# A change to a kernel

A Trainium2 kernel in raw Bass. Each change is traced through the code before it is run; then its result is given, and at the end why.

## The inputs

From the reference program:

~~~python
kernel_name = 'mk_conv_preact_d4_conv_nchw32_r4_824ed0'
~~~

The reference program's inputs, by name, type and shape:

~~~text
x: float32 [16, 32, 64, 64]
L0_conv_weights_r: float32 [4, 32, 32, 8, 16]
L0_conv_weights_i: float32 [4, 32, 32, 8, 16]
L1_conv_gain: float32 [1, 6]
L2_conv_weight: float32 [32, 32, 5, 5]
L3_conv_weights: float32 [32, 32, 64, 64]
~~~

## The kernel

This version passes the check below. Parts that the changes do not touch are left out, as marked.

~~~python
from contextlib import ExitStack
import numpy as np
import concourse.bass as bass
from concourse import mybir
F32 = mybir.dt.float32
F16 = mybir.dt.float16
I32 = mybir.dt.int32
ALU = mybir.AluOpType
ACT = mybir.ActivationFunctionType
AX = mybir.AxisListType
B, C, N = 16, 32, 64
P = 128
Q = B * C // P
IB = P // C
PIX = N * N
CH = 512
NCH = PIX // CH
ROWS = CH // N
SLOT = N // 2
# ... lines 20 to 27 left out
PS = 8
NB = 6
KS = 5
HN = N // 2
# ... lines 32 to 34 left out
START = 32
# ... lines 36 to 42 left out
    def two(m, k=2):
# ... lines 44 to 66 left out
    for half in range(2):
# ... lines 68 to 122 left out
class Program:
    def __init__(self, nc, ctx, ins, out):
        self.nc, self.ins, self.out, self.names = nc, ins, out, set()
        self.ctx = ctx
        self.X = self.sb(ctx, "X", [P, Q, PIX])
        self.ident = self.sb(ctx, "ident", [P, P])
# ... lines 129 to 131 left out
        self.st = self.sb(ctx, "st", [P, Q, 2])
# ... lines 133 to 135 left out
        self.rstd = self.sb(ctx, "rstd", [P, Q])
        self.shift = self.sb(ctx, "shift", [P, Q])
        self.eps = self.sb(ctx, "eps", [P, 2])
        self.banks = ctx.enter_context(nc.psum_tensor("bank", [P, 8, CH], F32))
# ... lines 140 to 145 left out
    def sb(self, ctx, name, shape, dt=F32):
        return ctx.enter_context(self.nc.sbuf_tensor(name, shape, dt))
    def sem(self, name):
        assert name not in self.names
        self.names.add(name)
        return self.ctx.enter_context(self.nc.semaphore(name))
# ... lines 152 to 154 left out
    def chunk_stats(self, dve, q, c, step):
        dve.sem_inc(self.pace, 1)
        dve.bn_stats(self.bn[:, c, :], self.X[:, q, c * CH:(c + 1) * CH]).then_inc(step, 1)
    def group_stats(self, dve, q, step):
        at = (NCH + 2) * q
        dve.wait_ge(step, at + NCH)
        dve.sem_inc(self.pace, 1)
        dve.bn_aggr(self.mv[:], self.bn[:].rearrange("p a b -> p (a b)")).then_inc(step, 1)
        dve.wait_ge(step, at + NCH + 1)
        dve.tensor_copy(self.st[:, q, 0:1], self.mv[:, 0:1])
        dve.scalar_tensor_tensor(self.st[:, q, 1:2], self.mv[:, 0:1], self.mv[:, 0:1], self.mv[:, 1:2],
                                 ALU.mult, ALU.add).then_inc(step, 1)
        dve.wait_ge(step, at + NCH + 2)
    def stats_stage(self, name, loads=(), copies=()):
        summed, read, deviation, done = (self.sem(f"{name}_{x}") for x in ("sum", "var", "dev", "norm"))
# ... lines 170 to 202 left out
    def normalise(self, act, dst, q, c, ready, patches=False):
        to, of = dst[:, c * CH:(c + 1) * CH], self.X[:, q, c * CH:(c + 1) * CH]
        if patches:
            to = to.rearrange("p (a y x) -> p a y x", a=PS, x=PS)
            of = of.rearrange("p (y a x) -> p a y x", y=PS, x=PS)
        act.activation(to, of, ACT.Identity,
                       scale=self.rstd[:, bass.ds(q, 1)], bias=self.shift[:, bass.ds(q, 1)]).then_inc(ready, 1)
def kernel_spectra_stage(pr, loads, filt):
    nc, ps = pr.nc, pr.psum
# ... lines 212 to 215 left out
    turned, rows_read = pr.sem("ks_turned"), pr.sem("ks_rows_read")
    made, made_read = pr.sem("ks_made"), pr.sem("ks_made_read")
    stored, step, eps = pr.kf_stored, pr.sem("ks_step"), pr.sem("ks_eps")
    x_groups = pr.ins["x"].rearrange("(q b) c h w -> q (b c) (h w)", b=IB)
    with ExitStack() as ctx:
        spec = [pr.sb(ctx, f"ks_spec{p}", [P, QUADS, 2, IB, N]) for p in range(2)]
        src = [pr.sb(ctx, f"ks_src{p}", [P, C // 2, 2, P]) for p in range(2)]
        rows = [pr.sb(ctx, f"ks_rows{p}", [P, 2, 2 * SLOT, C]) for p in range(2)]
        fw = pr.sb(ctx, "ks_fw", [P, N])
        fh, fh0 = (pr.sb(ctx, f"ks_{n}", [P, 2, P]) for n in ("fh", "fh0"))
        with nc.Block() as block:
# ... lines 227 to 249 left out
            def _(pe):
# ... lines 251 to 261 left out
                def transform_columns(n, p, u):
# ... lines 263 to 266 left out
                    def product(f, m, j, part, slots, mats):
                        half, at = slice(j * N, (j + 1) * N), SLOT * part + 4 * f
                        to = (f % 2 * 2 + m) * P
# ... lines 270 to 272 left out
                    for f in (2 * u, 2 * u + 1):
                        for m, part, j in np.ndindex(2, 2, 2):
                            last = product(f, m, j, part, 4, fh)
                    if u == 0:
                        for m, part, j in np.ndindex(2, 2, 2):
                            last = product(0, m, j, part, 1, fh0)
# ... lines 279 to 342 left out
class Forward:
    AHEAD = 3
    RING = 4
    def __init__(self, pr, ctx, name, mats, slot_at, rows_by_act, normal_by):
        self.pr, self.slot_at = pr, slot_at
        self.S = len(slot_at)
# ... lines 349 to 354 left out
        self.at = {u: n for n, u in enumerate(self.units)}
        self.rows_by = ["act" if j in rows_by_act else "dve" for j in range(NCH)]
        self.normal_by = normal_by
        self.turned, self.turned_read, self.high, self.made, self.kept = (
            pr.sem(f"{name}_{n}") for n in ("turned", "turned_read", "high", "made", "kept"))
        self.ready = {e: pr.sem(f"{name}_ready_{e}") for e in ("act", "dve", "pool")}
        self.rows_read = {e: pr.sem(f"{name}_rows_read_{e}") for e in ("act", "dve")}
        self.src = pr.sb(ctx, f"{name}_src", [P, self.RING, CH])
        self.th, self.tl = (pr.sb(ctx, f"{name}_{n}", [P, self.RING, CH], F16) for n in ("th", "tl"))
        self.rows = [pr.sb(ctx, f"{name}_rows{p}", [P, N, 2, 4 * self.S]) for p in range(2)]
# ... lines 365 to 382 left out
    def products(self, pe):
        ps, width = self.pr.psum, self.fh.shape[-1]
# ... lines 385 to 388 left out
        def turn(n):
            kind, q, i = self.units[n]
            if n >= self.RING:
                pe.wait_ge(self.turned_read, n - self.RING + 1)
            if kind == 0:
                e = self.normal_by(q, i)
                pe.wait_ge(self.ready[e], self.normal_count(e, q, i))
                for k in range(4):
                    m = pe.transpose(ps[n % 4][:, k * P:(k + 1) * P],
                                     self.src[:, (NCH * q + i) % self.RING, k * P:(k + 1) * P], self.pr.ident[:])
            else:
                if i == 0:
                    for e in ("act", "dve"):
                        if e in self.rows_by:
                            pe.wait_ge(self.rows_read[e], self.rows_count(e, q, NCH - 1))
                for k in range(4):
                    m = pe.transpose(ps[n % 4][:, k * P:(k + 1) * P],
                                     self.rows[q % 2][:, :, :, self.slot_at[i][k]].rearrange("p h r -> p (h r)"),
                                     self.pr.ident[:])
            m.then_inc(self.turned, 1)
# ... lines 409 to 424 left out
        turned = 0
# ... lines 426 to 439 left out
    def normalise(self, eng, e, q, j):
        pr = self.pr
        if q >= Q or self.normal_by(q, j) != e:
            return
        self.wait_source_free(eng, q, j)
        to, of = self.src[:, (NCH * q + j) % self.RING], pr.X[:, q, j * CH:(j + 1) * CH]
        scale, shift = pr.rstd[:, q:q + 1], pr.shift[:, q:q + 1]
        if e == "act":
            m = eng.activation(to, of, ACT.Identity, scale=scale, bias=shift)
        else:
            m = eng.tensor_scalar(to, of, scale, shift, ALU.mult, ALU.add)
        m.then_inc(self.ready[e], 1)
    def high_parts(self, act, keep):
        ps, units = self.pr.psum, self.units
# ... lines 454 to 479 left out
        ps, units = self.pr.psum, self.units
# ... lines 481 to 500 left out
def l0_forward_stage(pr, filt, mats, xb, wb, w_loaded, xb_loaded, y):
    nc, ps = pr.nc, pr.psum
    negated, moved = pr.sem("f0_negated"), [pr.sem(f"f0_moved{g}") for g in range(2)]
    S = KT // 4
    with ExitStack() as ctx:
        def normal_by(q, j):
            return "dve" if j in ((0, 1) if q == 0 else (2,)) else "act" if j in ((2,) if q == 0 else (6,)) else "pool"
# ... lines 508 to 511 left out
        with nc.Block() as block:
            @block.sync
            def _(sp):
                for p in range(2):
                    sp.wait_ge(pr.kf_stored[p], START + 16 * (C // IB))
                for w in range(4):
                    for part, n in enumerate(("L0_conv_weights_r", "L0_conv_weights_i")):
                        to = (w % 2 * 2 + part) * C
                        sp.dma_start(wb[to:to + C, w // 2].rearrange("p o x y -> p (o x y)"),
                                     pr.ins[n][w].rearrange("i o x y -> i (o x y)")).then_inc(w_loaded, 16)
                for q in range(Q - 1):
# ... lines 523 to 529 left out
                    for w in range(4):
                        for part in range(2):
                            to = (w % 2 * 2 + part) * C
# ... lines 533 to 540 left out
            def last_group(eng, copy, blocks):
                eng.wait_ge(negated, S * Q)
                for w in blocks:
                    n = len(L0_BLOCKS[w])
                    for part in range(2):
                        to = (w % 2 * 2 + part) * C
# ... lines 547 to 581 left out
def l0_mix_stage(pr, filt, xb, wb, w_loaded, xb_loaded, y):
    nc, ps = pr.nc, pr.psum
# ... lines 584 to 587 left out
    with ExitStack() as ctx:
        scaled = pr.sb(ctx, "c2_scaled", [P, C, KS * KS])
        parts = [pr.sb(ctx, f"c2_part{i}", [P, C, KS * KS], F16) for i in range(2)]
        with nc.Block() as block:
            @block.tensor
            def _(pe):
                pe.wait_ge(w_loaded, 16 * 8)
                pe.wait_ge(xb_loaded, 16 * 8 * (Q - 1))
                for t in range(KT // 4):
                    for n in range(PAIR):
                        for w in range(4):
# ... lines 599 to 603 left out
                            last = pe.matmul(ps[m // 16][w * C:(w + 1) * C, m % 16 * 2 * B:(m % 16 + 1) * 2 * B],
# ... lines 605 to 634 left out
def inverse_stage(pr, name, y, slots, modes, mats, rows4, loads, copies):
    nc, ps = pr.nc, pr.psum
    K = P // 2 if 2 * modes <= P // 2 else P
    SG = slots // 4
    HG = N // rows4 // 4
    AHEAD = 3
    per = CH // (rows4 * N)
    staged, turned, turned_read = (pr.sem(f"{name}_{n}") for n in ("staged", "turned", "turned_read"))
    made, made_read, turned2, turned2_read = (pr.sem(f"{name}_{n}") for n in
                                              ("made", "made_read", "turned2", "turned2_read"))
    pixels, added, step, next_const = (pr.sem(f"{name}_{n}") for n in ("pixels", "added", "step", "next_const"))
    padded = pr.sem(f"{name}_padded")
    with ExitStack() as ctx:
        yq = pr.sb(ctx, f"{name}_yq", [P, SG, modes, 2, IB])
        cols = pr.sb(ctx, f"{name}_cols", [P, slots, IB, C])
        rows = pr.sb(ctx, f"{name}_rows", [P, N, slots, 2])
        tt = [pr.sb(ctx, f"{name}_tt{p}", [P, CH]) for p in range(4)]
        mh, mh0, mw = mats
        with nc.Block() as block:
# ... lines 654 to 675 left out
            def _(pe):
                pe.sem_inc(turned, START)
                with pe.Fori(0, Q) as q:
                    def turn(s):
                        pe.wait_ge(staged, SG * q + s + 1)
                        if s >= 4:
                            pe.wait_ge(turned_read, SG * q + s - 3)
                        pe.sem_inc(pr.pace, 1)
                        for b in range(IB):
                            m = pe.transpose(ps[s % 4][0:K, b * P:(b + 1) * P],
                                             yq[:, s].rearrange("p k r b -> p (k r) b")[:, :, b], pr.ident[:])
                        m.then_inc(turned, 1)
# ... lines 688 to 729 left out
            def _(dve):
# ... lines 731 to 733 left out
                with dve.Fori(0, Q) as q:
# ... lines 735 to 741 left out
                    dve.wait_ge(added, START + NCH * q + NCH)
# ... lines 743 to 745 left out
            def _(act):
                with act.Fori(0, Q) as q:
                    def copy_columns(s):
                        act.wait_ge(turned, START + SG * q + s + 1)
                        act.copy(cols[0:K, 4 * s:4 * s + 4].rearrange("p s b o -> p b s o"),
                                 ps[s % 4][0:K, :].rearrange("p (b s o) -> p b s o", b=IB, s=4)
                                 ).then_inc(turned_read, 1)
# ... lines 753 to 760 left out
                    for g in range(HG):
# ... lines 762 to 764 left out
                        act.copy(tt[g % 4][:], ps[g % 4][:]).then_inc(turned2_read, 1)
def l3_inverse_stage(pr, xm, mats):
    nc, ps = pr.nc, pr.psum
    SG = SLOT // 4
    turned, first, first_read, made, pixels, added, stored = (pr.sem(f"i3_{n}") for n in (
        "turned", "first", "first_read", "made", "pixels", "added", "stored"))
    turned_read, made_read = ([pr.sem(f"i3_{n}{e}") for e in range(2)] for n in ("turned_read", "made_read"))
# ... lines 772 to 775 left out
    with ExitStack() as ctx:
        cols = pr.sb(ctx, "i3_cols", [P, IB, C, Q, SLOT])
        t = xm[:].rearrange("p s k r b -> p (s k r b)").rearrange("p (r h m) -> p r h m", r=2, h=N)
        def wait_read(eng, sems, by, n):
            for e in range(2):
                if e in by[:n]:
                    eng.wait_ge(sems[e], by[:n].count(e))
        with nc.Block() as block:
            @block.sync
            def _(sp):
                for c in range(NCH):
                    for q in range(Q):
                        sp.wait_ge(added, Q * c + q + 1)
                        at = slice(c * CH, (c + 1) * CH)
                        sp.dma_start(out_groups[q][:, at], pr.X[:, q, at]).then_inc(stored, 16)
                sp.wait_ge(stored, 16 * NCH * Q)
            @block.tensor
            def _(pe):
                def turn(b):
                    for a in range(SG * b, SG * b + SG):
                        q, half = a % SG // 2, a % 2
                        if a >= 4:
                            wait_read(pe, turned_read, turned_by, a - 3)
                        for s in range(4):
                            m = pe.transpose(ps[a % 4][:, s * P:(s + 1) * P],
                                             xm[:, 4 * half + s, :, :, IB * q + b].rearrange("p k r -> p (k r)"),
                                             pr.ident[:])
                        m.then_inc(turned, 1)
                def first_slot(b):
                    wait_read(pe, turned_read, turned_by, SG * b + SG)
                    pe.matmul(ps[4 + b][:, 0:P], m0[:], cols[:, b, :, :, 0].rearrange("p o q -> p (o q)"),
                              start=True, stop=True).then_inc(first, 1)
                def columns(b):
                    pe.wait_ge(first_read, b + 1)
                    for k in range(SG * b, SG * b + SG):
                        if k < 4:
                            wait_read(pe, turned_read, turned_by, SLOT - 3 + k)
# ... lines 813 to 828 left out
                for c in range(NCH):
                    if c >= 2:
                        pe.wait_ge(added, Q * (c - 1))
# ... lines 832 to 838 left out
            def copy_turned(eng, copy, e, a):
                if turned_by[a] == e:
                    b, q, half = a // SG, a % SG // 2, a % 2
                    eng.wait_ge(turned, a + 1)
                    copy(cols[:, b, :, q, 16 * half:16 * half + 16].rearrange("p o (s k) -> p o s k", s=4),
                         ps[a % 4][:].rearrange("p (s k o) -> p o s k", s=4, k=4)).then_inc(turned_read[e], 1)
            def copy_made(eng, copy, e, k):
                if made_by[k] == e:
                    eng.wait_ge(made, k + 1)
# ... lines 848 to 850 left out
            def _(dve):
# ... lines 852 to 864 left out
                for c in range(NCH):
                    dve.wait_ge(pixels, c + 1)
                    for q in range(Q):
                        x = pr.X[:, q, c * CH:(c + 1) * CH]
                        dve.tensor_tensor(x, x, ps[4 * (c % 2) + q][:], ALU.add).then_inc(added, 1)
            @block.scalar
            def _(act):
                for a in range(SLOT):
                    copy_turned(act, act.copy, 1, a)
                for k in range(SLOT):
                    copy_made(act, act.copy, 1, k)
def l1_edge_stage(pr, means, tables, edge, mm):
    nc, ps = pr.nc, pr.psum
    window, meant = (pr.sem(f"e1_{n}") for n in ("window", "meant"))
    seq, root, picked, spread = (pr.sem(f"e1_{n}") for n in ("seq", "root", "picked", "spread"))
    zeroed = pr.sem("e1_zeroed")
    gained, mask, mats = (pr.sem(f"e1_{n}") for n in ("gained", "mask", "mats"))
    HALO = ROWS + 2
    with ExitStack() as ctx:
        wide, pick, spread_m, shift_m, shift_rows = means
        dft, same, band, high_mask = tables
        gain, mk, md = pr.sb(ctx, "e1_gain", [NB, 1]), pr.sb(ctx, "e1_mk", [P, 2]), pr.sb(ctx, "e1_md", [P, 2, P])
        wq = pr.sb(ctx, "e1_wq", [P, Q, 252])
        sh = pr.sb(ctx, "e1_sh", [P, 3])
        m = pr.sb(ctx, "e1_m", [P, HALO, N + 2])
        d = pr.sb(ctx, "e1_d", [P, HALO, N])
        v = pr.sb(ctx, "e1_v", [P, HALO, N])
        g1, g2 = pr.sb(ctx, "e1_g1", [P, ROWS, N]), pr.sb(ctx, "e1_g2", [P, ROWS, N])
        es = pr.sb(ctx, "e1_es", [P, PS])
# ... lines 894 to 899 stand in the diff
                sp.dma_start(gain[:], pr.ins["L1_conv_gain"].rearrange("a n -> n a")).then_inc(gained, 16)
            @block.scalar
# ... lines 902 to 907 stand in the diff
                order = [2 * g + k for k in range(2) for g in range(PS // 2)]
                def mean(q, s, to, of):
                    at = slice(s // 2 * 2 * B, (s // 2 + 1) * 2 * B)
                    first = 124 - s % 2 * B
                    return pe.matmul(to[at, :], wq[:, q, first:first + 2 * B], of, start=q == 0 and s in started,
                                     stop=False, skip_group_check=True)
                for q in range(Q):
                    pe.wait_ge(window, q + 1)
                    rows = pr.X[:, q, :].rearrange("p (h w) -> p h w", w=N)
                    started = (0, 2, 4, 6)
                    for s in order:
                        mean(q, s, ps[0], pr.X[:, q, s * CH:(s + 1) * CH])
                    started = (1, 2, 4, 6)
                    for s in order:
                        if s > 0:
                            mean(q, s, ps[1][:, 0:N], rows[:, ROWS * s - 1, :])
                    started = (0, 2, 4, 6)
                    for s in order:
                        if s < PS - 1:
                            last = mean(q, s, ps[6][:, 0:N], rows[:, ROWS * s + ROWS, :])
                for q in range(Q):
                    last = pe.matmul(ps[3][:, 0:1], shift_m[:, q * P:(q + 1) * P], pr.shift[:, q:q + 1],
                                     start=q == 0, stop=q == Q - 1)
                last.then_inc(meant, 1)
                pe.wait_ge(gained, 16)
                pe.matmul(ps[4][:, 0:1], band[:], gain[:], start=True, stop=True).then_inc(mask, 1)
                pe.wait_ge(mats, 4)
                pe.matmul(ps[5][:, 0:2 * P], dft[:], md[:].rearrange("p t n -> p (t n)"), start=True,
                          stop=True).then_inc(mask, 1)
                pe.wait_ge(seq, 11)
                for s in range(PS):
                    last = pe.matmul(ps[2][0:B, s * PS:(s + 1) * PS], pick[:, B * s:B * s + B], es[:],
                                     start=True, stop=True)
                last.then_inc(picked, 1)
                pe.wait_ge(seq, 18)
                for q in range(Q):
                    last = pe.matmul(ps[3][:, q * N:(q + 1) * N], spread_m[:, q * P:(q + 1) * P], eb[:],
                                     start=True, stop=True)
                last.then_inc(spread, 1)
            @block.vector
            def _(dve):
                count = [0]
                def then(ins):
                    count[0] += 1
                    ins.then_inc(seq, 1)
                    dve.wait_ge(seq, count[0])
                for q in range(Q):
                    dve.tensor_scalar(wq[:, q], wide[:, 12 - IB * q:12 - IB * q + 252], pr.rstd[:, q:q + 1], None,
                                      ALU.mult).then_inc(window, 1)
# ... lines 957 to 959 left out
                dve.tensor_scalar(sh[:], shift_rows[:], ps[3][:, 0:1], None, ALU.mult).then_inc(zeroed, 1)
                dve.wait_ge(zeroed, 3)
                dve.tensor_scalar(m[:, 1:1 + ROWS, 1:1 + N], ps[0][:].rearrange("p (h w) -> p h w", w=N),
                                  sh[:, 0:1], None, ALU.add)
                dve.tensor_scalar(m[:, 0, 1:1 + N], ps[1][:, 0:N], sh[:, 1:2], None, ALU.add)
                then(dve.tensor_scalar(m[:, HALO - 1, 1:1 + N], ps[6][:, 0:N], sh[:, 2:3], None, ALU.add))
                dve.scalar_tensor_tensor(v[:], m[:, :, 1:1 + N], 2.0, m[:, :, 0:N], ALU.mult, ALU.add)
# ... lines 967 to 969 left out
                then(dve.tensor_tensor(v[:], v[:], m[:, :, 2:2 + N], ALU.add))
                dve.wait_ge(mats, 1)
                dve.tensor_tensor(mk[:, 1:2], mk[:, 0:1], high_mask[:], ALU.mult).then_inc(mats, 1)
                then(dve.scalar_tensor_tensor(g1[:], d[:, 1:1 + ROWS], 2.0, d[:, 0:ROWS], ALU.mult, ALU.add))
                then(dve.tensor_tensor(g1[:], g1[:], d[:, 2:2 + ROWS], ALU.add))
                dve.wait_ge(mats, 2)
                for t in range(2):
                    dve.tensor_scalar(md[:, t, :], dft[:], mk[:, t:t + 1], None, ALU.mult).then_inc(mats, 1)
                then(dve.tensor_tensor(g2[:], v[:, 2:2 + ROWS], v[:, 0:ROWS], ALU.subtract))
                then(dve.tensor_tensor(g2[:], g2[:], g2[:], ALU.mult))
                then(dve.tensor_tensor(g1[:], g1[:], g1[:], ALU.mult))
                then(dve.tensor_tensor(g2[:], g2[:], g1[:], ALU.add))
                then(dve.memset(lo[:], 0.0))
                dve.wait_ge(mask, 2)
                for t in range(2):
                    dve.tensor_tensor(mm[:, t, :], ps[5][:, t * P:(t + 1) * P], same[:], ALU.mult)
                dve.wait_ge(root, 1)
                then(dve.tensor_reduce(es[:], g1[:].rearrange("p y (c x) -> p c y x", x=PS), AX.XY, ALU.add))
                dve.wait_ge(picked, 1)
                then(dve.tensor_scalar(eb[:], ps[2][0:B, 0:N], 1.0 / (PS * PS), None, ALU.mult))
                then(dve.tensor_reduce(lo[:, 0:1], eb[:], AX.X, ALU.min))
                then(dve.tensor_scalar(eb[:], eb[:], lo[:, 0:1], None, ALU.subtract))
                then(dve.tensor_reduce(lo[:, 1:2], eb[:], AX.X, ALU.max))
                then(dve.tensor_scalar(lo[:, 2:3], lo[:, 1:2], 1e-6, None, ALU.add))
# ... lines 994 to 1082 stand in the diff
        self.raw = pr.sb(ctx, "c2_raw", [P, C, KS * KS])
        self.high, self.low = (pr.sb(ctx, f"c2_{n}", [P, 3, 3, 4, C], F16) for n in ("w_high", "w_low"))
        self.largest = pr.sb(ctx, "c2_largest", [P, 1])
        self.high_odd, self.low_odd = (pr.sb(ctx, f"c2_{n}", [P, 3, 3, 4, C], F16) for n in ("w_high_odd", "w_low_odd"))
        self.top = pr.sb(ctx, "c2_top", [1, 1])
        self.ones = pr.sb(ctx, "c2_ones", [1, P])
        self.power = pr.sb(ctx, "c2_power", [P, 4])
        self.loaded, self.found, self.spread = (pr.sem(f"c2_{n}") for n in (
# ... lines 1091 to 1099 left out
    def find_largest(self, dve):
        dve.wait_ge(self.loaded, 64)
        dve.tensor_reduce(self.largest[:], self.raw[:].rearrange("p o y -> p (o y)"), AX.X, ALU.max,
                          apply_absolute_value=True)
    def odd_copies(self):
        return [(to[a:a + 2 * C], of[2 * C - a:4 * C - a]) for a in (0, 2 * C)
                for to, of in ((self.high_odd, self.high), (self.low_odd, self.low))]
    def spread_largest(self, pe):
        bank = self.pr.psum[7]
        pe.transpose(bank[0:1, 0:P], self.largest[:], self.pr.ident[:]).then_inc(self.spread, 1)
        pe.wait_ge(self.found, 1)
        pe.matmul(bank[:, P:P + 1], self.ones[:], self.top[:], start=True, stop=True).then_inc(self.spread, 1)
        pe.wait_ge(self.found, 2)
    def find_power(self, dve):
        bank, power = self.pr.psum[7], self.power
        dve.wait_ge(self.spread, 1)
        dve.tensor_reduce(self.top[:], bank[0:1, 0:P], AX.X, ALU.max).then_inc(self.found, 1)
        dve.wait_ge(self.spread, 2)
# ... lines 1118 to 1125 left out
    def lay_out(self, dve, scaled, parts, seq):
        flat = "p o y -> p (o y)"
        dve.tensor_scalar(scaled[:].rearrange(flat), self.raw[:].rearrange(flat), self.power[:, 3:4], W_UP,
                          ALU.mult, ALU.mult).then_inc(seq, 1)
        dve.wait_ge(seq, 1)
        dve.tensor_copy(parts[0][:].rearrange(flat), scaled[:].rearrange(flat)).then_inc(seq, 1)
# ... lines 1132 to 1138 left out
        for to, of in zip((self.high, self.low), parts):
# ... lines 1140 to 1144 left out
def l2_stage(pr, filt):
    nc, ps = pr.nc, pr.psum
    ready, padded, high, low = ([pr.sem(f"c2_{n}{b}") for b in range(IB)] for n in ("ready", "padded", "high", "low"))
    conv, added, step, scales = (pr.sem(f"c2_{n}") for n in ("conv", "added", "step", "scales"))
# ... lines 1149 to 1151 left out
    with ExitStack() as ctx:
# ... lines 1153 to 1155 left out
        with nc.Block() as block:
# ... lines 1157 to 1163 left out
            def pad(eng, copy, q, b):
                eng.wait_ge(ready[b], 4 * q + 4)
                for p in range(4):
                    at, ry = slice(p * C, (p + 1) * C), row_parity(b, p)
                    I = R[at, b, 1 - ry:1 - ry + HN]
                    for to, of in ((slice(0, HP, HP - 1), slice(1, HP - 2, HP - 4)),) if p % 2 == 0 else (
                            (slice(HP - 2, HP - 1), slice(HP - 3, HP - 2)), (slice(HP - 1, HP), slice(1, 2))):
                        copy(I[:, :, to], I[:, :, of]).then_inc(padded[b], 1)
                eng.wait_ge(padded[b], PADS * q + 6)
                first, second = R[0:2 * C, b], R[2 * C:P, b]
                even, odd = (first, second) if b % 2 == 0 else (second, first)
                copy(even[:, 0:HP:HP - 1, :], even[:, 1:HP - 2:HP - 4, :]).then_inc(padded[b], 1)
                copy(odd[:, HP - 2, :], odd[:, HP - 3, :]).then_inc(padded[b], 1)
                copy(odd[:, HP - 1, :], odd[:, 1, :]).then_inc(padded[b], 1)
            def low_part(eng, q, b):
                eng.wait_ge(high[b], q + 1)
# ... lines 1180 to 1182 left out
            def _(act):
                act.wait_ge(scales, 1)
                def group(q, pads):
                    def normalise(b):
                        at = slice(b * C, (b + 1) * C)
                        act.wait_ge(low[b], START + q)
                        for p in range(4 if pads else 2):
                            to, of = parity(q, b, p)
                            act.activation(to, of, ACT.Identity, scale=nrm[at, 0, bass.ds(q, 1)],
                                           bias=nrm[at, 1, bass.ds(q, 1)]).then_inc(ready[b], 1)
# ... lines 1193 to 1209 left out
            def _(pool):
                for b in range(IB):
                    pool.sem_inc(low[b], START)
# ... lines 1213 to 1216 left out
            def _(pe):
                pr.keep_warm(pe, 26)
                for q in range(Q):
                    for n in range(TILES // 2):
                        pair, half = n % 2, n // 2
                        pe.wait_ge(added, START + 32 * q + 8 * n - 24)
# ... lines 1223 to 1246 left out
            def _(dve):
# ... lines 1248 to 1251 left out
                for b in range(IB):
                    at = slice(b * C, (b + 1) * C)
                    for p in range(2, 4):
                        to, of = parity(0, b, p)
# ... lines 1256 to 1259 left out
                with dve.Fori(0, Q) as q:
                    for n in range(TILES // 2):
                        half = n // 2
# ... lines 1263 to 1268 left out
                        for odd, oy, ox in np.ndindex(2, 2, 2):
# ... lines 1270 to 1274 left out
                            of = ps[2 * n + (oy + odd) % 2][o * C:(o + 1) * C, :]
# ... lines 1276 to 1281 left out
def l3_forward_stage(pr, mats, xm, kf0, loaded0):
    with ExitStack() as ctx:
        def normal_by(q, j):
            return "dve" if q == 0 and j < 2 else "act" if q == 0 and j == 2 else "pool"
# ... lines 1286 to 1311 left out
def l3_mix_stage(pr, xm, kf0, loaded):
    nc, ps = pr.nc, pr.psum
    PAIRS = SLOT // 8
    UNITS = 4
    H = N // 2
    staged, copied, mixed, mixed_read, fix, zeroed = (pr.sem(f"m3_{n}") for n in (
        "staged", "copied", "mixed", "mixed_read", "fix", "zeroed"))
    with ExitStack() as ctx:
# ... lines 1320 to 1331 left out
        with nc.Block() as block:
            @block.sync
            def _(sp):
                load_kernel_spectra(sp, pr, kf[1], 0, 1, loaded[1])
                with sp.Fori(1, PAIRS) as i:
                    for p in range(2):
                        sp.wait_ge(mixed, START + UNITS * i + 2 * p - 2)
# ... lines 1339 to 1343 left out
            def _(dve):
                def stage(i, l):
                    for j in range(2):
                        dve.tensor_copy(real(l, j, 0), spectrum(i, l, j, 0).rearrange("p k r b -> p k (r b)"))
                        for s2 in range(2):
                            of, to = spectrum(i, l, j, s2), imaginary(l, j, s2)
                            dve.tensor_copy(to[:, :, B:2 * B], of[:, :, 0, :])
                            last = dve.tensor_scalar(to[:, :, 0:B], of[:, :, 1, :], -1.0, None, ALU.mult)
                    return last
                for l in range(UNITS):
# ... lines 1354 to 1357 left out
                    last = stage(0, l)
                    if l < 2:
                        last.then_inc(fix, 1)
# ... lines 1361 to 1363 left out
                        last = dve.tensor_copy(imaginary(l, 0, 0)[:, 0, B:2 * B], xm[0:C, 0, H * l, 1, :])
                    last.then_inc(staged, 1)
                with dve.Fori(1, PAIRS) as i:
                    for l in range(UNITS):
                        dve.wait_ge(mixed, START + UNITS * i + l - 1)
                        stage(i, l).then_inc(staged, 1)
            @block.tensor
            def _(pe):
                pe.sem_inc(mixed, START)
                pr.keep_warm(pe, 16)
                pe.wait_ge(zeroed, 2)
                with pe.Fori(0, PAIRS) as i:
                    for l in range(UNITS):
                        p, half = l // 2, l % 2
                        if half == 0:
                            pe.wait_ge(loaded[p], 64 * i + 64)
                        pe.wait_ge(staged, UNITS * i + l + 1)
                        pe.wait_ge(copied, UNITS * i + l + 1)
                        pe.wait_ge(mixed_read, START + UNITS * i + l - 1)
                        pe.sem_inc(pr.pace, 1)
                        for m in range(H):
                            for j in range(2):
                                at = (2 * p + j) * C
                                last = pe.matmul(ps[4 * half + m // 8][at:at + C, m % 8 * N:(m % 8 + 1) * N],
# ... lines 1388 to 1390 left out
                        last.then_inc(mixed, 1)
            @block.scalar
            def _(act):
                act.sem_inc(mixed_read, START)
# ... lines 1395 to 1398 left out
                def read(i, l):
                    act.wait_ge(mixed, START + UNITS * i + l + 1)
                    p, half = l // 2, l % 2
# ... lines 1402 to 1413 left out
                with act.Fori(1, PAIRS) as i:
                    for l in range(UNITS):
                        act.wait_ge(mixed, START + UNITS * i + l - 1)
# ... lines 1417 to 1422 left out
def matrices(pr, ctx, shapes, dt=F32):
    tiles = [pr.sb(ctx, f"c_{n}", shape, dt) for n, shape in shapes]
    return tiles, [(t, n) for t, (n, _) in zip(tiles, shapes)]
def four_layers(nc, ins, out, stop=None):
    with ExitStack() as ctx:
        pr = Program(nc, ctx, ins, out)
# ... lines 1429 to 1431 left out
        with ExitStack() as first:
            filt = Filter5(pr, first)
            with ExitStack() as layer:
                fwd, fwd_loads = matrices(pr, layer, [("l0_fw", [P, 2, 4 * KT]), ("l0_fh", [P, 2, 2 * KX])], F16)
                inv, inv_loads = matrices(pr, layer, [("l0_ih", [P, P]), ("l0_iw", [P, 4 * N])])
                kernel_spectra_stage(pr, fwd_loads + inv_loads + last_loads, filt)
                pr.stats_stage("n0")
                y = pr.sb(layer, "l0_y", [P, KT // 4, P // 4, 2, B])
                with ExitStack() as inner:
                    w_loaded, xb_loaded = pr.sem("l0_weights"), pr.sem("l0_xb_loaded")
                    xb = pr.sb(inner, "l0_xb", [P, 2, Q, KT, K2, 2, IB])
                    wb = pr.sb(inner, "l0_wb", [P, 2, C, K2, KT])
                    l0_forward_stage(pr, filt, (*fwd, None), xb, wb, w_loaded, xb_loaded, y)
                    l0_mix_stage(pr, filt, xb, wb, w_loaded, xb_loaded, y)
                tables, table_loads = matrices(pr, layer, [("l1_dft", [P, P]), ("l1_same", [P, P]),
                                                           ("l1_band", [NB, P]), ("l1_high", [P, 1])])
                means, mean_loads = matrices(pr, layer, [("l1_mean", [P, 264]), ("l1_pick", [P, P]),
                                                         ("l1_spread", [B, Q * P]), ("l1_shift", [P, Q * P]),
                                                         ("l1_rows", [P, 3])])
# ... lines 1451 to 1457 stand in the diff
                l1_filter_stage(pr, mm, edge)
            if stop == 1: return dump(pr)
            pr.stats_stage("n2")
            l2_stage(pr, filt)
        if stop == 2: return dump(pr)
        with ExitStack() as layer:
            xm = pr.sb(layer, "xm", [P, SLOT // 4, N, 2, B])
            with ExitStack() as inner:
                kf0 = pr.sb(inner, "m3_kf0", [P, 2, C, N])
                loaded = [pr.sem(f"m3_load{p}") for p in range(2)]
# ... lines 1468 to 1471 left out
def dump(pr):
    s = pr.sem("dump")
    with pr.nc.Block() as block:
        @block.sync
        def _(sp):
            og = pr.out.rearrange("(q b) c h w -> q (b c) (h w)", b=IB)
            for q in range(Q):
                sp.dma_start(og[q], pr.X[:, q, :]).then_inc(s, 16)
# ... lines 1480 to 1493 left out
~~~

## The check

Each version is built for the chip and then run in the instruction-level simulator with its race detector on. The run must end, and the outputs must be finite and agree with the reference within bounds. A version can fail by a data race, a semaphore race, a deadlock, NaN or inf, wrong values, a read of memory that it has not written, or a refusal by the build. The simulator fills memory that was never written with NaN and refuses most reads of bytes that still belong to an earlier tile.

## Change 1, to the kernel above

~~~diff
--- before.py
+++ after.py
@@ -894,6 +894,10 @@
         eb = pr.sb(ctx, "e1_eb", [B, N])
         lo = pr.sb(ctx, "e1_lo", [B, 4])
         sq_eps = pr.sb(ctx, "e1_eps", [P, 1])
+        def widen(copy, q):
+            of = ps[3][:, q * N:(q + 1) * N].rearrange("p (s c) -> p s c", c=PS)
+            return copy(edge[:, q].rearrange("p s (c x) -> p s c x", x=PS),
+                        of.unsqueeze(3).broadcast_to([P, PS, PS, PS]))
         with nc.Block() as block:
             @block.sync
             def _(sp):
@@ -902,6 +906,9 @@
             def _(act):
                 act.wait_ge(seq, 10)
                 act.activation(g1[:], g2[:], ACT.Sqrt, bias=sq_eps[:, 0:1]).then_inc(root, 1)
+                act.wait_ge(spread, 1)
+                for q in range(Q // 2):
+                    widen(act.copy, q)
             @block.tensor
             def _(pe):
                 pr.keep_warm(pe, 16)
@@ -994,89 +1001,150 @@
                 then(dve.reciprocal(lo[:, 3:4], lo[:, 2:3]))
                 then(dve.tensor_scalar(eb[:], eb[:], lo[:, 3:4], 0.5, ALU.mult, ALU.mult))
                 dve.wait_ge(spread, 1)
-                dve.tensor_copy(edge[:].rearrange("p q n -> p (q n)"), ps[3][:, 0:Q * N])
+                for q in range(Q // 2, Q):
+                    widen(dve.tensor_copy, q)
 def l1_filter_stage(pr, mm, edge):
     nc, ps = pr.nc, pr.psum
-    ready, turned = pr.sem("p1_ready"), pr.sem("p1_turned")
-    turned_read, filtered, added, scaled = (pr.sem(f"p1_{n}") for n in ("turned_read", "filtered", "added", "scaled"))
-    finished, step = pr.sem("p1_finished"), pr.sem("p1_step")
+    UNITS, AHEAD, RING = NCH * Q, 3, 3
+    ready = {e: pr.sem(f"p1_ready_{e}") for e in ("act", "dve", "pool")}
+    squared = {e: pr.sem(f"p1_squared_{e}") for e in ("act", "dve")}
+    turned, turned_read, filtered = (pr.sem(f"p1_{n}") for n in ("turned", "turned_read", "filtered"))
+    scaled, finished, added, summed = (pr.sem(f"p1_{n}") for n in ("scaled", "finished", "added", "summed"))
+    def normal_by(n):
+        return {1: "dve", 2: "pool"}.get(n, "act") if n < AHEAD else "pool" if n % NCH in (2, 6) else "act"
+    def square_by(n):
+        return "dve" if n % NCH in (1, 3, 5) else "act"
+    def count(by, e, n):
+        return sum(by(m) == e for m in range(n))
     with ExitStack() as ctx:
-        src = pr.sb(ctx, "p1_src", [P, PIX])
+        src = pr.sb(ctx, "p1_src", [P, NCH, CH])
         tt = [pr.sb(ctx, f"p1_tt{p}", [P, CH]) for p in range(2)]
-        tmp = [pr.sb(ctx, f"p1_tmp{p}", [P, PS, PS * PS]) for p in range(2)]
+        tmp = [pr.sb(ctx, f"p1_tmp{p}", [P, 2 * PS, HN]) for p in range(RING)]
+        waste = {e: pr.sb(ctx, f"p1_waste_{e}", [P, 2 * PS, HN]) for e in squared}
+        sums = pr.sb(ctx, "p1_sums", [P, Q, 2, NCH])
+        def block_of(n):
+            q, j = divmod(n, NCH)
+            rows, half = divmod(j, 2)
+            return pr.X[:, q, :].rearrange("p (s y x) -> p s y x", s=4, x=N)[:, rows, :, HN * half:HN * half + HN]
+        def result(n, t):
+            two = pr.banks[:, 2 + 2 * (n % RING):4 + 2 * (n % RING)]
+            return two.rearrange("p h (y t x) -> p t (h y) x", t=2, x=HN)[:, t]
+        def normalise(eng, e, n):
+            if n >= UNITS or normal_by(n) != e:
+                return
+            q, j = divmod(n, NCH)
+            if q:
+                eng.wait_ge(turned, n - NCH + 1)
+            to = src[:, j].rearrange("p (k y x) -> p k y x", k=4, x=PS)
+            of = block_of(n).rearrange("p y (k x) -> p k y x", x=PS)
+            scale, shift = pr.rstd[:, q:q + 1], pr.shift[:, q:q + 1]
+            if e == "act":
+                m = eng.activation(to, of, ACT.Identity, scale=scale, bias=shift)
+            else:
+                m = eng.tensor_scalar(to, of, scale, shift, ALU.mult, ALU.add)
+            m.then_inc(ready[e], 1)
         with nc.Block() as block:
             @block.tensor
             def _(pe):
-                pe.sem_inc(turned, START)
+                def turn(n):
+                    e = normal_by(n)
+                    pe.wait_ge(ready[e], count(normal_by, e, n + 1))
+                    if n >= 2:
+                        pe.wait_ge(turned_read, n - 1)
+                    for k in range(4):
+                        m = pe.transpose(ps[n % 2][:, k * P:(k + 1) * P], src[:, n % NCH, k * P:(k + 1) * P],
+                                         pr.ident[:])
+                    m.then_inc(turned, 1)
                 pr.keep_warm(pe, 6)
-                with pe.Fori(0, Q) as q:
-                    def turn(j):
-                        pe.wait_ge(ready, NCH * q + j + 1)
-                        if j >= 2:
-                            pe.wait_ge(turned_read, NCH * q + j - 1)
-                        for k in range(4):
-                            m = pe.transpose(ps[j % 2][:, k * P:(k + 1) * P],
-                                             src[:, (4 * j + k) * P:(4 * j + k + 1) * P], pr.ident[:])
-                        m.then_inc(turned, 1)
-                    turn(0)
-                    for j in range(NCH):
-                        if j + 1 < NCH:
-                            turn(j + 1)
-                        pe.wait_ge(turned_read, NCH * q + j + 1)
-                        if j == 0:
-                            pe.wait_ge(added, START + NCH * q)
-                        if j >= 2:
-                            pe.wait_ge(added, START + NCH * q + j - 1)
-                        for k in range(4):
-                            for h in range(2):
-                                at = slice(h * PS * PS, (h + 1) * PS * PS)
-                                m = pe.matmul(ps[2 + 2 * (j % 2) + h][:, k * P:(k + 1) * P],
-                                              tt[j % 2][at, k * P:(k + 1) * P], mm[at, :, at], start=True, stop=True)
-                        m.then_inc(filtered, 1)
+                turn(0)
+                for n in range(UNITS):
+                    if n + 1 < UNITS:
+                        turn(n + 1)
+                    pe.wait_ge(turned_read, n + 1)
+                    if n >= RING:
+                        pe.wait_ge(added, n - RING + 1)
+                    for k in range(4):
+                        for h in range(2):
+                            at = slice(h * PS * PS, (h + 1) * PS * PS)
+                            to = ps[2 + 2 * (n % RING) + h][:].rearrange("p (y t k x) -> p k t y x", t=2, k=4, x=PS)
+                            m = pe.matmul(to[:, k], tt[n % 2][at, k * P:(k + 1) * P], mm[at, :, at],
+                                          start=True, stop=True)
+                    m.then_inc(filtered, 1)
             @block.scalar
             def _(act):
-                with act.Fori(0, Q) as q:
-                    act.wait_ge(turned, START + NCH * q)
-                    for j in range(3):
-                        pr.normalise(act, src, q, j, ready, True)
-                    for j in range(NCH):
-                        act.wait_ge(turned, START + NCH * q + j + 1)
-                        if j >= 2:
-                            act.wait_ge(filtered, NCH * q + j - 1)
-                        act.copy(tt[j % 2][:], ps[j % 2][:]).then_inc(turned_read, 1)
-                        if j + 3 < NCH:
-                            pr.normalise(act, src, q, j + 3, ready, True)
+                def square(n):
+                    if square_by(n) == "act":
+                        q, j = divmod(n, NCH)
+                        act.wait_ge(added, n + 1)
+                        if count(square_by, "act", n):
+                            act.wait_ge(squared["act"], count(square_by, "act", n))
+                        act.activation(waste["act"][:], block_of(n), ACT.Square, scale=1.0 / N,
+                                       accum_out=sums[:, q, 1, j:j + 1]).then_inc(squared["act"], 1)
+                for n in range(AHEAD):
+                    normalise(act, "act", n)
+                for n in range(UNITS):
+                    act.wait_ge(turned, n + 1)
+                    if n >= 2:
+                        act.wait_ge(filtered, n - 1)
+                    act.copy(tt[n % 2][:], ps[n % 2][:]).then_inc(turned_read, 1)
+                    normalise(act, "act", n + AHEAD)
+                    if n >= AHEAD:
+                        square(n - AHEAD)
+                for n in range(UNITS - AHEAD, UNITS):
+                    square(n)
             @block.vector
             def _(dve):
-                dve.sem_inc(added, START)
-                with dve.Fori(0, Q) as q:
-                    for j in range(NCH):
-                        dve.wait_ge(filtered, NCH * q + j + 1)
-                        if j >= 2:
-                            dve.wait_ge(finished, NCH * q + j - 1)
-                        two = pr.banks[:, 2 + 2 * (j % 2):4 + 2 * (j % 2)].rearrange("p h (k t n) -> p t k h n", k=4, t=2)
-                        at = edge[:, q, PS * j:PS * j + PS].rearrange("p (k h) -> p k h", h=2)
-                        dve.tensor_tensor(tmp[j % 2][:].rearrange("p (k h) n -> p k h n", h=2), two[:, 1],
-                                          at.unsqueeze(3).broadcast_to([P, 4, 2, PS * PS]),
-                                          ALU.mult).then_inc(scaled, 1)
-                        x = pr.X[:, q, j * CH:(j + 1) * CH].rearrange("p (y k h x) -> p k h y x", y=PS, h=2, x=PS)
-                        dve.tensor_tensor(x, x, two[:, 0].rearrange("p k h (y x) -> p k h y x", x=PS),
-                                          ALU.add).then_inc(added, 1)
-                        if j >= 2:
-                            pr.chunk_stats(dve, q, j - 2, step)
-                    for j in (NCH - 2, NCH - 1):
-                        dve.wait_ge(finished, NCH * q + j + 1)
-                        pr.chunk_stats(dve, q, j, step)
-                    pr.group_stats(dve, q, step)
+                def scale(n):
+                    q, j = divmod(n, NCH)
+                    dve.wait_ge(filtered, n + 1)
+                    if n >= RING:
+                        dve.wait_ge(finished, n - RING + 1)
+                    at = edge[:, q, :].rearrange("p (s h) x -> p s h x", h=2)[:, j // 2, :, HN * (j % 2):HN * (j % 2) + HN]
+                    dve.tensor_tensor(tmp[n % RING][:].rearrange("p (h y) x -> p h y x", h=2),
+                                      result(n, 1).rearrange("p (h y) x -> p h y x", h=2),
+                                      at.unsqueeze(2).broadcast_to([P, 2, PS, HN]), ALU.mult).then_inc(scaled, 1)
+                def add(n):
+                    q, j = divmod(n, NCH)
+                    dve.wait_ge(finished, n + 1)
+                    x = block_of(n)
+                    dve.scalar_tensor_tensor(x, result(n, 0), 1.0, x, ALU.mult, ALU.add,
+                                             accum_out=sums[:, q, 0, j:j + 1]).then_inc(added, 1)
+                def square(n):
+                    if square_by(n) == "dve":
+                        q, j = divmod(n, NCH)
+                        dve.wait_ge(added, n + 1)
+                        if count(square_by, "dve", n):
+                            dve.wait_ge(squared["dve"], count(square_by, "dve", n))
+                        dve.scalar_tensor_tensor(waste["dve"][:], block_of(n), 1.0 / PIX, block_of(n), ALU.mult, ALU.mult,
+                                                 accum_out=sums[:, q, 1, j:j + 1]).then_inc(squared["dve"], 1)
+                for n in range(AHEAD):
+                    normalise(dve, "dve", n)
+                for n in range(UNITS):
+                    scale(n)
+                    if n >= 2:
+                        square(n - 2)
+                    if n:
+                        add(n - 1)
+                add(UNITS - 1)
+                for n in (UNITS - 2, UNITS - 1):
+                    square(n)
+                dve.wait_ge(added, UNITS)
+                for e in squared:
+                    dve.wait_ge(squared[e], count(square_by, e, UNITS))
+                dve.tensor_reduce(pr.st[:].rearrange("p q t -> p (q t)"), sums[:].rearrange("p q t c -> p (q t) c"),
+                                  AX.X, ALU.add).then_inc(summed, 1)
+                dve.wait_ge(summed, 1)
+                dve.tensor_scalar(pr.st[:, :, 0], pr.st[:, :, 0], 1.0 / PIX, None, ALU.mult).then_inc(summed, 1)
+                dve.wait_ge(summed, 2)
             @block.gpsimd
             def _(pool):
-                with pool.Fori(0, Q) as q:
-                    for j in range(NCH):
-                        pool.wait_ge(scaled, NCH * q + j + 1)
-                        pool.wait_ge(added, START + NCH * q + j + 1)
-                        x = pr.X[:, q, j * CH:(j + 1) * CH].rearrange("p (y a x) -> p a y x", y=PS, x=PS)
-                        pool.tensor_tensor(x, x, tmp[j % 2][:].rearrange("p a (y x) -> p a y x", x=PS),
-                                           ALU.add).then_inc(finished, 1)
+                for n in range(AHEAD):
+                    normalise(pool, "pool", n)
+                for n in range(UNITS):
+                    pool.wait_ge(scaled, n + 1)
+                    x = block_of(n)
+                    pool.tensor_tensor(x, x, tmp[n % RING][:], ALU.add).then_inc(finished, 1)
+                    normalise(pool, "pool", n + AHEAD)
 class Filter5:
     def __init__(self, pr, ctx):
         self.pr = pr
@@ -1451,7 +1519,7 @@
                 inverse_stage(pr, "i0", y, KT, P // 4, (inv[0], inv[0], inv[1]), 4, mean_loads + table_loads,
                               filt.odd_copies())
                 if stop == 0: return dump(pr)
-                edge = pr.sb(layer, "edge", [P, Q, N])
+                edge = pr.sb(layer, "edge", [P, Q, PS, N])
                 mm = pr.sb(layer, "mm", [P, 2, P])
                 pr.stats_stage("n1")
                 l1_edge_stage(pr, means, tables, edge, mm)
~~~

### Trace

1. Hunks in order.
   - Edge stage, helper: `widen(copy, q)` reads 64 columns of `ps[3]` and writes `edge[:, q]`, now [P, 8, 64] per q.
   - Edge stage, scalar: waits `spread`, then widens q = 0, 1.
   - Edge stage, vector: the single `tensor_copy` becomes widen for q = 2, 3.
   - Filter stage: rewritten from dynamic loops to 32 unrolled units. It changes `src`, `tt`, `tmp` (ring of 3), `waste`, `sums`, banks 0-1 and 2-7, and the semaphores `ready`, `squared`, `turned`, `turned_read`, `filtered`, `scaled`, `finished`, `added`, `summed`.
   - `edge` grows from 1 KiB to 4*8*64*4 = 8 KiB per partition.

2. `widen` shapes. `of` is [P, 8, 8], broadcast to [P, 8, 8, 8]. The target `edge[:, q]` viewed `p s c x` is [P, 8, 8, 8]. These match, and the PE writes `ps[3][:, q*N:(q+1)*N]` before `spread`. Data are ready for both engines.

3. Who else touches bank 3 while `widen` runs? The PE's `last.then_inc(spread, 1)` follows its last write there, so the PE is out. The scalar engine does `act.wait_ge(spread, 1)` and reads `ps[3][:, 0:128]` in two copies. The vector engine does `dve.wait_ge(spread, 1)` and reads `ps[3][:, 128:256]`.
   - Could one engine be late enough to separate them? The PE waits `seq` 18. The vector's last `then` before its wait is the eb scaling. Counting the `then` calls: m 1, two v/d steps within the omitted lines, and so on, up to this scaling, which feeds `eb` to the spread matmuls. So the vector already stands at the wait.
   - The scalar engine has had nothing after its Sqrt, which released `root` much earlier, so it stands there too. One increment releases both.
   - Is there any semaphore between the two sets of copies? None is incremented or waited.
   - Column ranges are disjoint, and both sides only read. The Trainium skill's PSUM page says that does not help: ScalarE read with VectorE read on one bank and quadrant raises the collision error, even at disjoint columns of the bank, and most colliding reads return wrong data. Both accesses cover all 128 partitions, hence all four quadrants of bank 3. This is an unordered bank conflict.

4. Filter indices. `block_of(n)` for n = 13: q = 1, j = 5, rows = 2, half = 1, giving 16 rows by 32 columns. `src[:, j]` as (k 4, y 16, x 8) matches `p k y x` of the block. After the transpose, the partitions are (h, y, x) of two patches. `tt[at, kP:(k+1)P]` with `at` 64 rows gives one patch per matmul.
   - The output view (y t k x) has 8*2*4*8 = 512 columns; `to[:, k]` is 2*8*8 = 128, equal to `mm[at, :, at]`. The old output also differed in rank from that operand, at the same size.
   - `result` reads y*64 + t*32 + x, with x = 8k + x8. This matches. Each matmul starts and stops alone, so clearing bits loses no sum. The two row halves go to different banks.

5. Edge indexing in `scale`: [P, 4, 2, 64] at j // 2 and 32 columns gives [P, 2, 32], broadcast over y to [P, 2, 8, 32]. The row patch is 2*(j // 2) + h. Correct.

6. Ring waits.
   - `turn(n)` into `ps[n % 2]` waits `turned_read` n - 1, so copy n - 2 is done.
   - `tt[n % 2]` waits `filtered` n - 1, so matmul n - 2 is done.
   - Matmul n waits `added` n - 2, so unit n - 3 is added. That add came after its `finished`, which came after its `scaled`, so both reads of the bank pair are over. At n = 3, `added` >= 1 and banks 2, 3 are reused.
   - `tmp[n % 3]` waits `finished` n - 2. Closed.
   - `src[:, j]` for n = 8 waits `turned` 1. Closed.

7. Can the units deadlock? At n = 10 (pool normalises n = 10, since 10 % 8 = 2), pool produces it after add 7. That needs `scaled` 8, from matmul 7, which needs `added` 5. `turn(10)` is in PE trip 9, after matmul 8, which needs `added` 6. The vector adds 5 in trip 6 after scale 6, which needs matmul 6. Nothing points forward. Scalar's square(n - 3) needs `added` n - 2, made in vector trip n - 2, which needs matmul n - 2 and hence copy n - 2, already issued. Last trips: `add(31)` waits `finished` 32, then scalar's square 31 follows. No cycle.

8. Is X updated in order? Pool's `tensor_tensor(x, x, tmp)` waits `scaled`, which follows the normalised read through `ready`, `turned`, `turned_read` and `filtered`. The vector then waits `finished` n + 1 and adds. Squares wait `added`. Blocks of other units are disjoint bytes. Closed.

9. Semaphores: `ready` and `squared` are split by engine, and every other one has one incrementing engine. `count` for the squares gives 12 for vector and 20 for scalar, both waited before the reduction. Closed.

10. Statistics: `sums[..., 0, :]` holds sums of x, later multiplied by 1/4096. Squares use (x/64)^2 or x*x/4096, both E[x^2]; `st` had mean and mean^2 + var, the same quantity. Every column of `sums` is written before the reduce. How the vector `accum_out` folds under two multiplies is not shown; the Trainium skill does not say.

11. Operand legality: pool touches only SBUF. Each vector instruction has at most one PSUM tensor input. Patterns have three free dimensions at most. The space total cannot be formed.

12. Weighing. The filter rewrite closes throughout: its riskiest access, matmul n into the ring of bank pairs, is held by `pe.wait_ge(added, n - RING + 1)`. The edge stage does not close. Both engines are freed by the same `spread` increment and read bank 3 with nothing between them, on every schedule. The forecast is a PSUM bank conflict there, before the filter stage begins. The remaining doubt is whether the detector counts two reads as a conflict.

Verdict before the run: it fails with a data race (chance of passing: 36 in 100).

### Result

The version failed with a data race.

~~~text
PsumBankConflict: PSUM bank conflict (core 0): Activation READ(bank) and the earlier DVE READ(bank) both use PSUM bank 3, partitions 0-31, and nothing orders them: the earlier instruction is DVE instruction #407 and engine Activation is only synchronized with DVE instructions through #405.
Prior Instruction I-3895 : DVE TensorCopy out=[dt.float32@edge_set+1536:[[2048, 128], [1, 512]]] in=[dt.float32@bank_set+1728:[[4096, 128], [1, 64], [0, 8]]] 
Current Instruction I-3697 : ACT TensorCopy wait:S[e1_spread]>=1 out=[dt.float32@edge_set:[[2048, 128], [1, 512]]] in=[dt.float32@bank_set+1536:[[4096, 128], [1, 64], [0, 8]]] 
~~~

## Trying a fix

Step 3 found this fault: I-3697 (Activation, `edge` q = 0) and DVE instruction #407, I-3895 (q = 3), both read bank 3 after `spread`. Separate banks supply the cure and keep the split; bank 5's last printed reads, into `mm`, precede `seq` 18.

~~~diff
--- before.py
+++ after.py
@@ -896,5 +896,5 @@
         sq_eps = pr.sb(ctx, "e1_eps", [P, 1])
         def widen(copy, q):
-            of = ps[3][:, q * N:(q + 1) * N].rearrange("p (s c) -> p s c", c=PS)
+            of = ps[3 + 2 * (q // 2)][:, q * N:(q + 1) * N].rearrange("p (s c) -> p s c", c=PS)
             return copy(edge[:, q].rearrange("p s (c x) -> p s c x", x=PS),
                         of.unsqueeze(3).broadcast_to([P, PS, PS, PS]))
@@ -949,5 +949,5 @@
                 pe.wait_ge(seq, 18)
                 for q in range(Q):
-                    last = pe.matmul(ps[3][:, q * N:(q + 1) * N], spread_m[:, q * P:(q + 1) * P], eb[:],
+                    last = pe.matmul(ps[3 + 2 * (q // 2)][:, q * N:(q + 1) * N], spread_m[:, q * P:(q + 1) * P], eb[:],
                                      start=True, stop=True)
                 last.then_inc(spread, 1)
~~~

Scalar now reads only bank 3 and vector only bank 5, each after `spread`. The spread matmuls wait `seq` 18, later than vector's reads of bank 5 for `mm`, and that bank's earlier matmul was closed with `stop=True`. No allocation or count changes. The main risk is the filter stage, hidden until now, above all the fold of vector's `accum_out`; its ring waits look closed, so passing is likelier than not. Chance of passing: 77 in 100.

The patched version passed the check.

The pass confirms that the bank split removes the reported conflict and shows no second fault behind it. It was not run on a chip. The patch cures the fault and keeps both the divided copies and their overlap. A semaphore between the two sets of copies in the edge stage would also have served, but it would have given up that overlap.

## Why change 1 failed

The rule is in the message and in the Trainium skill's PSUM page: two engines may not access one bank and quadrant at once, reads against reads included, whatever the columns. In the kernel before the change, one vector `tensor_copy` read all four products, so no second reader existed.

A chip would be harmed if the reads overlap: that page measured `PSUM_COLLISION` and mostly wrong data for ScalarE-read with VectorE-read. This kernel on a chip: not run.

The trace in hindsight. The forecast was right, and step 3 decided it. The result settles the doubt in step 12: the checker does count two reads as a conflict.

One detail of step 3 is false and rests on left-out lines: "two v/d steps within the omitted lines". Counting back from `pe.wait_ge(seq, 18)`, the last `eb` scaling is 18, the `es` reduction 11 and the `lo` memset 10. The printed `then(dve.tensor_tensor(v[:], v[:], m[:, :, 2:2 + N], ALU.add))` is therefore 3, so one such call is left out. The conclusion that the vector engine reaches its wait stands.

Step 10 left the `accum_out` folding open. The patched version runs those instructions and its outputs agree with the reference, so in the simulator the sums serve as the change intends. The same pass bears out step 12's view that the filter stage closes.

To carry over. When a PSUM read is split between ScalarE and VectorE, check that the halves lie in different banks or 32-partition quadrants, or that a semaphore orders them; disjoint columns do not separate two reads.
